# A change to a kernel

A Trainium2 kernel in raw Bass. Each change is traced through the code before it is run; then its result is given, and at the end why.

## The inputs

From the reference program:

~~~python
kernel_name = 'mk_macaron_d1_jaxref_r4_83dea8'
~~~

The reference program's inputs, by name, type and shape:

~~~text
L0_attn_x: float32 [4, 512, 512]
L0_attn_qkv_w: float32 [16, 48]
L0_attn_conv_w0: float32 [8, 1, 3, 3]
L0_attn_conv_b0: float32 [8]
L0_attn_conv_w1: float32 [8, 1, 3, 3]
L0_attn_conv_b1: float32 [8]
L0_attn_proj_w: float32 [16, 16]
L0_attn_proj_b: float32 [16]
L0_attn_ln_w: float32 [16]
L0_attn_ln_b: float32 [16]
L0_ffn_w12: float32 [8, 512, 512]
L0_ffn_w3: float32 [8, 512, 256]
L0_ffn_router_w: float32 [8, 512]
L0_ffn_expert_bias: float32 [8]
L0_ffn_sw1: float32 [2048, 512]
L0_ffn_sw2: float32 [2048, 512]
L0_ffn_sw3: float32 [512, 2048]
~~~

## The kernel

This version passes the check below. Parts that the changes do not touch are left out, as marked.

~~~python
from contextlib import ExitStack
import concourse.bass as bass
from concourse import mybir
ALU = mybir.AluOpType
ACT = mybir.ActivationFunctionType
AX = mybir.AxisListType
F32 = mybir.dt.float32
BF16 = mybir.dt.bfloat16
I32 = mybir.dt.int32
P = 128
EPS = 1e-5
class Count:
    def __init__(self, sem):
        self.sem = sem
# ... lines 15 to 28 left out
def macaron(nc, x, wall, rwT, ebias, qkvw, projw, projb, convw, convb, lnw, lnb, out):
    ROWS, D = x.shape
    NDC = D // P
    E = rwT.shape[1]
    NU = (wall.shape[0] - 1) // 2
    WW = wall.shape[2]
    HC = 256
    KT = HC // P
    NT = ROWS // P
    IMG = 512
    TI = IMG // P
    IMAGES = ROWS // IMG
    NB = (2 * ROWS + E * (P - 1)) // P
    C = qkvw.shape[0]
    H = C // 2
    WL = 8
    NTOK = WL * WL
    PL = NTOK * H
    HALVES = 2 * IMAGES
# ... lines 48 to 52 left out
    UNIT = NU * KT
    UNITS = 2 * IMAGES
    SLOTS_ALL = UNITS * UNIT
    ROUTED_AT = (UNIT + 7, 7 * UNIT + 4)
    assert W3OFF + KT * D == WW and NB == 39 and UNIT == 16 and NU == E and NT == 16
# ... lines 58 to 68 left out
    with ctx:
# ... lines 70 to 110 left out
        conv_tmp = sb("conv_tmp", [P, WL * (WL - 1) * H])
# ... lines 112 to 116 left out
        def S(name):
            if name not in sems:
                sems[name] = Count(ctx.enter_context(nc.semaphore(name)))
            return sems[name]
# ... lines 121 to 130 left out
        def words(at, n, dt=F32):
            a = region[:, at:at + n]
            return a if dt == F32 else a.bitcast(dt)
        def T(q):
            return rows[:, q, :]
# ... lines 136 to 145 left out
        logit3 = T(8)[:, D // 2:D // 2 + 8 * 3 * E].rearrange("p (t e) -> p t e", t=8)
# ... lines 147 to 157 left out
        def chunk(s):
            return order_of(s // UNIT)[s % UNIT // KT]
# ... lines 160 to 163 left out
        for ex in range(E):
            at = 2 * ex + 3 if ex < E - 1 else UNIT + 4
# ... lines 166 to 177 left out
        def raw_wait(e, kind, n):
            if n >= NU:
                e.wait_ge(S(f"expert_loaded{n - NU}").sem, 16)
            elif kind != "down":
# ... lines 182 to 225 left out
        def load_gu(e, s):
            u, m = s // UNIT, s % UNIT // KT + 2
            w = order_of(u)[m]
            if u == 1:
                e.wait_ge(S(f"split_stored{w % 2}").sem, 16 * NU // 2)
            e.wait_ge(S("h_u").sem, s + 1)
            e.dma_start(wb[:, w % 2, :, 0:GU], wsplit[w, :, :, 0:GU]).then_inc(S(f"gu_loaded{w % 2}").sem, 16)
        def load_down(e, s):
            u, m = s // UNIT, s % UNIT // KT + 2
            w = order_of(u)[m]
            e.wait_ge(S("h_d").sem, 4 * (s + 1))
            e.dma_start(wb[:, w % 2, :, GU:WW], wsplit[w, :, :, GU:WW]).then_inc(S(f"down_loaded{w % 2}").sem, 16)
        def reload_after(s):
            return s >= UNIT and s % 2 == 1 and s % UNIT < UNIT - 2 * KT
        def tile_slot(n):
            return TILE_SLOT[n]
        def row_of(n):
            t = n % NT
            return slice(t * P, (t + 1) * P)
        def crossed(e, n):
            e.wait_ge(S(f"p_xt{n % 4}").sem, 16 * (n // 4 + 1))
        def kept(e, n):
            e.wait_ge(S(f"p_kept{n % 4}").sem, 16 * (n // 4 + 1))
        class Prep:
            def __init__(self, n):
                self.n, self.f, self.i, self.tt = n, n // NT, n % NT // TI, n % TI
                self.j = n - NT
# ... lines 253 to 258 stand in the diff
                self.xr = T(base + self.q) if self.f else T((0, 1, 2, 3, 6, 7)[n % 6])
# ... lines 260 to 266 stand in the diff
                last = self.n - (4 if self.j >= 4 or self.n < 6 else 2)
                if self.low_rows and self.j < 4:
                    evacuated(e, 3)
                elif last >= 0:
                    e.wait_ge(S("p_third").sem, last + 1)
                    kept(e, last)
                    crossed(e, last)
            def sp_load(self, e):
                n = self.n
                if not self.f:
                    if n >= 6:
                        e.wait_ge(S("side_made").sem, piece("third", n - 6))
                    e.dma_start(self.xr, x[row_of(n), :]).then_inc(S(f"x_loaded{n % 6}").sem, 16)
                    return
                if self.tt == 0:
                    e.wait_ge(S("t_stored").sem, HALF_MOVES * (2 * self.i + 2))
                if self.low_rows:
                    evacuated(e, 3 + self.i)
                self.parts_free(e)
                e.dma_start(self.xr, x1d[row_of(n), :]).then_inc(S(f"p_rows{self.tt}").sem, 16)
                if self.j >= 4:
                    e.wait_ge(S("side_made").sem, piece("third", n - 4))
                e.dma_start(self.xc, attd[row_of(n), :]).then_inc(S(f"p_rows{self.tt}").sem, 16)
            def sp_store(self, e):
# ... lines 291 to 293 left out
            def sp_cross(self, e):
# ... lines 295 to 300 left out
                if self.f and self.tt == 0 and self.i < IMAGES - 1:
                    e.wait_ge(S("h_u").sem, UNIT * (self.i + 2 + 1))
# ... lines 303 to 338 left out
                if self.f:
                    e.wait_ge(S(f"p_x2st{self.tt}").sem, 16 * (self.j // 4 + 1))
                e.activation(self.parts[:, 0:D], self.xc, ACT.Copy).then_inc(S("p_hi").sem, 1)
            def vec_low(self, e):
                e.wait_ge(S("p_hi").sem, self.n + 1)
                e.tensor_tensor(self.parts[:, D:2 * D], self.xc, self.parts[:, 0:D], ALU.subtract).then_inc(S("p_lo").sem, 1)
            def vec_rest(self, e):
                e.wait_ge(S("p_hi").sem, self.n + 1)
                if self.low_by_vec:
                    e.wait_ge(S("p_lo").sem, self.n + 1)
                e.tensor_tensor(self.xc, self.xc, self.parts[:, 0:D], ALU.subtract).then_inc(S("p_rest").sem, 1)
            def act_low(self, e):
                e.wait_ge(S("p_rest").sem, self.n + 1)
                e.activation(self.parts[:, D:2 * D], self.xc, ACT.Copy).then_inc(S("p_lo").sem, 1)
            def vec_third(self, e):
                e.wait_ge(S("p_rest").sem, self.n + 1)
                e.wait_ge(S("p_lo").sem, self.n + 1)
                e.tensor_tensor(self.third, self.xc, self.parts[:, D:2 * D], ALU.subtract).then_inc(S("p_third").sem, 1)
            def pe_third(self, e, ps):
                if self.n == 0:
                    e.wait_ge(S("identb_ready").sem, 1)
                e.wait_ge(S("p_third").sem, self.n + 1)
                for c in range(NDC):
                    cols = slice(c * P, (c + 1) * P)
# ... lines 363 to 369 stand in the diff
                if self.n == 0:
                    e.wait_ge(S("router_parts").sem, 1)
                crossed(e, self.n)
                e.wait_ge(S("side_read").sem, piece("third", self.n))
                for c in range(NDC):
                    for k, part in enumerate((self.to[:, 0, c, self.cols], self.to[:, 1, c, self.cols], self.xT3[:, c * P:(c + 1) * P])):
                        m = e.matmul(ps[:, 0:3 * E], part, rw3[:, c].rearrange("p k e -> p (k e)"),
                                     start=(c == 0 and k == 0), stop=(c == NDC - 1 and k == 2))
                m.then_inc(S("side_made").sem, 1)
            def act_logits(self, e, ps):
                if self.n >= 8:
                    e.wait_ge(S("p_logit").sem, self.n // 4 - 1)
                e.activation(logit3[:, self.n % 8, :], ps[:, 0:3 * E], ACT.Copy).then_inc(S("side_read").sem, 1)
        def vec_logits(e, g):
            e.wait_ge(S("side_read").sem, piece("logits", 4 * g + 3))
            four = slice(4 * (g % 2), 4 * (g % 2) + 4)
            at = 4 * g % NT
            e.tensor_reduce(scores[:, at:at + 4, :], logit3[:, four, :].rearrange("p t (k e) -> p t e k", k=3), AX.X,
                            ALU.add).then_inc(S("p_logit").sem, 1)
        def vec_router(e):
            e.wait_ge(S("router_loaded").sem, 16)
            for k in range(3):
                if k:
                    e.wait_ge(S("router_part").sem, 2 * k - 1)
                    e.tensor_tensor(rw[:], rw[:], rw3[:, :, k - 1, :], ALU.subtract).then_inc(S("router_part").sem, 1)
                    e.wait_ge(S("router_part").sem, 2 * k)
                e.tensor_copy(rw3[:, :, k, :], rw[:]).then_inc(S("router_part" if k < 2 else "router_parts").sem, 1)
        def row_stats(e, o, row, q, name):
            o.sync()
            o.do(e.bn_stats(stats[:, q, :], row))
            o.sync()
            o.do(e.bn_aggr(mv[:, q, :], stats[:, q, :]))
            o.sync()
            e.tensor_scalar(mv[:, q, 1:2], mv[:, q, 1:2], EPS, None, ALU.add).then_inc(S(name).sem, 1)
        def pool_root(e, q, var, root, n):
            e.wait_ge(S(var).sem, n + 1)
            e.tensor_tensor(rstd[:, q, :], mv[:, q, 1:2], nhalf[:], ALU.pow).then_inc(S(root).sem, 1)
        EVACS = [(UNIT, 0, x, x1p, False), (ROUTED_AT[0], 1, x, x1p, False), (2 * UNIT, 1, x1p, x1d, True),
                 (3 * UNIT, 2, x1p, x1d, True), (4 * UNIT, 3, x1p, x1d, True), (5 * UNIT, 0, x2d, x2p, False),
                 (6 * UNIT, 1, x2d, x2p, False), (7 * UNIT, 2, x2d, x2p, False), (ROUTED_AT[1], 3, x2d, x2p, False),
                 (8 * UNIT, 3, None, out, False)]
        EV_AT = [ev[0] for ev in EVACS]
# ... lines 412 to 418 stand in the diff
                self.v = v
                self.end, self.i, self.src, self.dst, self.ln = EVACS[v]
                self.k = sum(ev[4] for ev in EVACS[:v])
            def tile(self, tt):
                return T((5, 8, 2, 6)[tt] if self.v == LAST else tt)
            def rows(self, tt):
                return slice(self.i * IMG + tt * P, self.i * IMG + (tt + 1) * P)
            def sp_load(self, e):
                v = self.v
                if v == 0:
                    e.wait_ge(S("side_made").sem, piece("third", NT - 1))
                elif v in (2, 3):
                    combined(e, NT // 2 * (v - 1))
                else:
                    evacuated(e, v - 1)
                if 4 <= v < 8:
                    for n in range(NT + 4 * (v - 4) + 2, NT + 4 * (v - 3)):
                        kept(e, n)
                        crossed(e, n)
                        e.wait_ge(S("side_made").sem, piece("third", n))
                for tt in range(TI):
                    e.dma_start(T(tt), self.src[self.rows(tt), :]).then_inc(S(f"ev_x{tt}").sem, 16)
            def vec_sum(self, e, o):
                v = self.v
                for tt in range(TI):
                    t = self.tile(tt)
                    if v == LAST:
                        e.wait_ge(S("c_sum").sem, 2 * NT - TI + tt + 1)
# ... lines 447 to 451 left out
                if self.ln:
                    for tt in range(TI):
                        e.wait_ge(S("ev").sem, 4 * v + tt + 1)
                        row_stats(e, o, T(tt), 4 + tt, "ev_var")
            def pool_rstd(self, e):
                for tt in range(TI):
                    pool_root(e, 4 + tt, "ev_var", "ev_rstd", 4 * self.k + tt)
            def vec_norm(self, e):
                for tt in range(TI):
                    e.wait_ge(S("ev_rstd").sem, 4 * self.k + tt + 1)
                    e.wait_ge(S(f"ev_stored{tt}").sem, EV_STORED[self.v] - 16)
                    e.tensor_scalar(T(tt), T(tt), mv[:, 4 + tt, 0:1], rstd[:, 4 + tt, :], ALU.subtract,
                                    ALU.mult).then_inc(S("ev_ln").sem, 1)
            def sp_store(self, e):
                for tt in range(TI):
                    e.wait_ge(S("ev").sem, 4 * self.v + tt + 1)
                    e.dma_start(self.dst[self.rows(tt), :], self.tile(tt)).then_inc(S(f"ev_stored{tt}").sem, 16)
            def sp_store_ln(self, e):
                for tt in range(TI):
                    e.wait_ge(S("ev_ln").sem, 4 * self.k + tt + 1)
                    e.dma_start(xln2[self.rows(tt), :], T(tt)).then_inc(S(f"ev_stored{tt}").sem, 16)
        def evacuated(e, v):
            for tt in range(TI):
                e.wait_ge(S(f"ev_stored{tt}").sem, EV_STORED[v])
        WAYS = 3
        KEPT = 2 * NT - TI
        def combine_stores(m):
            return 2 if m < TI else 1 if m < KEPT else 0
        def stored_value(m):
            return 16 * sum(combine_stores(k) for k in range(m % WAYS, m + 1, WAYS))
# ... lines 482 to 484 left out
        class Combine:
            def __init__(self, m):
                self.m, self.f, self.q = m, m // NT, m % WAYS
                self.t = m % NT
                self.i = self.t // TI
                self.ln = m < TI
                self.a, self.b, self.r = (T(3 * self.q + k) for k in range(3))
                if m == 2 * NT - 1:
                    self.r = T(6)
# ... lines 494 to 498 left out
            def free(self, e):
# ... lines 500 to 502 left out
                elif self.m == 2 * NT - 1:
# ... lines 504 to 551 left out
        CHOSEN, WEIGHTS, PLACED = 19, 6, 41
        def advance(routing, n):
            for _ in range(n):
                next(routing)
        def pe_ranks(e, f, ps):
# ... lines 557 to 559 left out
            e.matmul(ps[:, P:P + NT * E], ones[:], msum, start=True, stop=True,
                     skip_group_check=True).then_inc(S("side_made").sem, 1)
        def act_ranks(e, f, ps):
            e.activation(ranked, ps[:, 0:2 * P], ACT.Copy).then_inc(S("side_read").sem, 1)
        def vec_list(e, o, f, k):
# ... lines 565 to 567 left out
            e.wait_ge(S("side_made").sem, piece("list", f, 0) if k else piece("ranks", f))
# ... lines 569 to 580 left out
        def pe_list(e, f, k, ps):
# ... lines 582 to 584 left out
            m.then_inc(S("side_made").sem, 1)
        def vec_idx(e, o, f):
            e.wait_ge(S("side_read").sem, piece("list", f, 1))
# ... lines 588 to 592 left out
        def route(e, o, f):
            at = 0
            small = []
            for shape in ((NT, E),) * 6 + ((NT + 1, E),) + ((NT, 1),) * 6 + ((E, 1),) * 2 + ((NB, E), (NB, 1)):
# ... lines 597 to 599 left out
                small.append(a.rearrange("p (a b) -> p a b", a=shape[0]) if shape[1] > 1 else a)
# ... lines 601 to 658 left out
            e.wait_ge(S("side_read").sem, piece("ranks", f))
# ... lines 660 to 699 left out
        def bias_product(e, ps):
            e.wait_ge(c_in.sem, CONSTS)
            e.matmul(ps[0:1, 0:64], cbcol[0:64, :], projf[0:64, :], start=True, stop=True).then_inc(S("side_made").sem, 1)
# ... lines 703 to 708 left out
        def attention_constants(e, o):
# ... lines 710 to 721 left out
            e.wait_ge(S("side_read").sem, piece("bias", 0))
# ... lines 723 to 726 left out
            o.do(e.tensor_tensor(wproj[:, :, 1, :], wproj[:, :, 0, :], lw[:][:, None, :].to_broadcast(full), ALU.mult))
            b4 = brow.rearrange("p (g t s c) -> p g t s c", g=4, t=4, s=2)
            yield from centre(b4[0:1, 0, :, 0, :], pbf[0:1, :].rearrange("p (t c) -> p t c", t=4), 1, mean4[0:1, :])
            o.do(e.tensor_tensor(b4[0:1, 0, :, 1, :], b4[0:1, 0, :, 0, :],
                                 lw[0:1, :][:, None, :].to_broadcast([1, 4, C]), ALU.mult))
            o.sync()
            yield
            for g in range(1, 4):
                o.do(e.tensor_copy(brow[0:1, g * P:(g + 1) * P], brow[0:1, 0:P]))
            o.sync()
            yield
            src = brow
            for q in range(3):
                o.do(e.tensor_copy(bpart[q][0:1, :], src[0:1, :]))
                o.sync()
                yield
                if q < 2:
                    o.do(e.tensor_tensor(brest[0:1, :], src[0:1, :], bpart[q][0:1, :], ALU.subtract))
                    o.sync()
                    yield
                    src = brest
            e.engine_nop().then_inc(S("bias_parts").sem, 1)
            yield
        HALF_MOVES = 16 * 8
# ... lines 751 to 757 stand in the diff
        NORM_SLOT = [b + 2 for b in B_SLOT[:-1]] + [B_SLOT[-1] + 2]
        OUT_AT = [((n + 2, 0), (n + 2, 1)) for n in NORM_SLOT[:-1]] + [((NORM_SLOT[-1] + 1, 4), (NORM_SLOT[-1] + 1, 5))]
# ... lines 760 to 783 stand in the diff
        SUM_SLOT = [TILE[4 * g + 3][LOGITS][0] + 1 for g in range(2 * IMAGES)]
        LIST_SLOT = [s + 4 for s in ROUTE_SLOT]
# ... lines 786 to 792 stand in the diff
            d, b, end = D_SLOT[h], B_SLOT[h], h == HALVES - 1
            PIECES += [(d - 2, m, "turn", h, m) for m in range(2)]
            PIECES += [((d - 2, 2), (d - 2, 5), (d - 1, 2), (d - 1, 5))[k] + ("qkv", h, k) for k in range(PAIRS)]
            PIECES += [(b, 4 + m, "back", h, m) for m in range(2)]
            PIECES += [(b + 1, 1 + 2 * k, "proj", h, k) for k in range(2)]
            PIECES += [OUT_AT[h][m] + ("out", h, m) for m in range(2)]
        PIECES.sort(key=lambda p: p[:2])
        PIECE_NO = {p[2:]: k for k, p in enumerate(PIECES)}
        def pieces_at(s, pos):
            return [(k, p[2:]) for k, p in enumerate(PIECES) if p[:2] == (s, pos)]
        def piece(kind, n, m=0):
            return PIECE_NO[kind, n, m] + 1
        def both(k):
            return k >= 0 and PIECES[k][2] in ("qkv", "proj")
        def pieces_before(s):
            return sum(p[0] < s for p in PIECES)
        WORKS = [("scores", 0, x) for x in range(4)] + [("max", 0, 0)] + [("scores", 1, x) for x in range(4)] + [
            ("max", 1, 0), ("sums", 0, 0)] + [("values", 0, x) for x in range(4)] + [("sums", 1, 0)] + [
            ("values", 1, x) for x in range(4)] + [("merge", 0, 0)]
        SHARE = {"scores": (1.3, 3.5), "values": (1.4, 3.6), "max": (1.5,), "sums": (0.7, 1.3), "merge": (2.8,)}
        PE_SHARE = {"third": 0.3, "logits": 0.5, "turn": 0.7, "qkv": 0.7, "back": 0.7, "proj": 1.2, "out": 0.7}
        def share(w):
            kind, r, x = w
# ... lines 816 to 822 stand in the diff
        COMBINE_SLOT = [ROUTED_AT[0] + 1 + 2 * (m // 3) + m % 3 // 2 for m in range(8)]
        COMBINE_SLOT += [2 * UNIT + 3 + m for m in range(8)]
        COMBINE_SLOT += [ROUTED_AT[1] + 2 * (m // 3) + m % 3 // 2 for m in range(NT)]
        WORK_SLOT = []
        for h, (d, b) in enumerate(zip(D_SLOT, B_SLOT)):
            left = [spare(h, s) for s in range(d, b)]
            rate = sum(left) / sum(share(w) for w in WORKS)
            at, room, done = d, left[0], 0.0
            WORK_SLOT.append({})
            for w in WORKS:
                cost = share(w) * rate
                while done + cost / 2 > room and at < b - 1:
                    at += 1
                    room += left[at - d]
                done += cost
                WORK_SLOT[-1][w] = at
        EXP_SLOT = [[at["max", r, 0] + 1 for r in range(2)] for at in WORK_SLOT]
        CONV_SLOT = EXP_SLOT
        def works_at(h, s):
            return [w for w in WORKS if WORK_SLOT[h][w] == s]
        class Half:
            def __init__(self, h):
                self.h, self.b = h, h // 2
                q = h % 2
# ... lines 847 to 863 left out
            def sp_load(self, e):
# ... lines 865 to 867 left out
                else:
                    e.wait_ge(S("side_made").sem, piece("out", h - 2, 1))
# ... lines 870 to 876 left out
            def sp_reload(self, e):
                e.wait_ge(S("side_made").sem, piece("qkv", min(self.h + 1, HALVES - 1), PAIRS - 1))
# ... lines 879 to 881 left out
            def sp_store(self, e):
                e.wait_ge(S("side_read").sem, piece("out", self.h, 1))
# ... lines 884 to 886 left out
            def pe_turn(self, e, m, ps):
# ... lines 888 to 892 left out
                mm.then_inc(S("side_made").sem, 1)
            def act_turn(self, e, m, ps):
                if m == 0:
                    if self.h >= 2:
                        e.wait_ge(S("t_out").sem, self.h - 1)
                    elif self.h == 0:
                        e.wait_ge(S("x3_kept").sem, 16)
                e.activation(self.tok[:, m * 512:(m + 1) * 512], ps[:], ACT.Copy).then_inc(S("side_read").sem, 1)
            def pe_qkv(self, e, k, ps):
                e.wait_ge(S("side_read").sem, piece("turn", self.h, k // 2))
# ... lines 903 to 908 left out
                mm.then_inc(S("side_made").sem, 1)
# ... lines 910 to 936 left out
            def vec_work(self, e, o, kind, r, k):
                h = self.h
                two = slice(k * 2 * P // 2, (k + 1) * 2 * P // 2)
                if kind == "scores":
                    if r == 0 and k == 0:
                        e.wait_ge(S("side_read").sem, piece("qkv", h, PAIRS - 1))
# ... lines 943 to 948 left out
                elif kind == "max":
# ... lines 950 to 955 left out
                elif kind == "sums":
# ... lines 957 to 961 left out
                elif kind == "values":
# ... lines 963 to 966 left out
                else:
# ... lines 968 to 972 left out
                    e.wait_ge(S("t_cv").sem, 2 * h + 2)
# ... lines 974 to 983 left out
            def pool_conv(self, e, o, r):
# ... lines 985 to 988 left out
                t = conv_tmp[:].rearrange("p (w b c) -> p w b c", w=WL, b=n)
# ... lines 990 to 993 left out
                for tap, a, b in ((0, slice(1, WL), slice(0, n)), (2, slice(0, n), slice(1, WL))):
# ... lines 995 to 1000 left out
                    else:
                        ins.then_inc(S("t_cv").sem, 1)
            def pe_back(self, e, m, ps):
# ... lines 1004 to 1008 left out
                mm.then_inc(S("side_made").sem, 1)
            def act_back(self, e, m, ps):
                e.activation(self.back[:, m * 512:(m + 1) * 512], ps[:], ACT.Copy).then_inc(S("side_read").sem, 1)
            def pe_proj(self, e, k, ps):
                if self.h == 0 and k == 0:
                    e.wait_ge(S("bias_moved").sem, 96)
                e.wait_ge(S("side_read").sem, piece("back", self.h, k))
# ... lines 1016 to 1024 left out
                mm.then_inc(S("side_made").sem, 1)
# ... lines 1026 to 1038 left out
            def vec_spread(self, e, o):
                e.wait_ge(S("side_read").sem, piece("proj", self.h, 1))
# ... lines 1041 to 1057 left out
            def pe_out(self, e, m, ps):
# ... lines 1059 to 1063 left out
                mm.then_inc(S("side_made").sem, 1)
# ... lines 1065 to 1067 left out
        def preps(s, stage):
            return [Prep(n) for n in range(2 * NT) if TILE[n][stage] == s]
        def combines(s):
            return [Combine(m) for m in range(2 * NT) if COMBINE_SLOT[m] == s]
        def evac_after(s):
            return [Evac(v) for v, at in enumerate(EV_AT) if at == s and s not in ROUTED_AT]
        def evac_ln_at(s):
            return [Evac(v) for v, at in enumerate(EV_AT) if at + 1 == s and EVACS[v][4]]
        at = [R_QKV]
# ... lines 1077 to 1090 left out
        with nc.Block() as blk:
            @blk.sync
            def _(e):
                for n in range(4):
                    Prep(n).sp_load(e)
                def load(dst, src):
                    e.dma_start(dst, src).then_inc(c_in.sem, 16)
                def const_load(k):
# ... lines 1099 to 1103 left out
                    elif 1 <= k <= 8:
                        t = k - 1
                        part = slice(C * t, C * t + C)
                        j = t % 4
                        w6 = wqkv[part, :].rearrange("p (a n) -> p a n", a=6)
                        q6 = qkvw.rearrange("p (a c) -> p a c", a=6)
                        e.dma_start(w6[:, 0, j:4 * H:4], q6[:, 0, :], allow_slow_non_contiguous=True).then_inc(c_in.sem, 16)
                        load(w6[:, 1:6, H * j:H * j + H], q6[:, 1:6, :])
                        load(projf[part, C * j:C * j + C], projw)
                    elif k == 9:
                        load(pbf[0:1, :], projb[:, 0:64])
                        load(cbcol, convb)
                def slot(s):
                    for p in preps(s, LOADED):
                        p.sp_load(e)
                    for v in range(LAST):
                        if s == EV_LOAD[v]:
                            Evac(v).sp_load(e)
                    for ev in evac_after(s):
                        ev.sp_store(e)
                    for ev in evac_ln_at(s):
                        ev.sp_store_ln(e)
                    for c in combines(s):
                        c.sp_store(e)
                    for c in combines(s + 1):
                        if c.m % NT >= WAYS:
# ... lines 1130 to 1136 stand in the diff
                        for n in range(4, 6):
                            Prep(n).sp_load(e)
                        for n in range(4):
                            Prep(n).sp_keep(e)
                        load_raw(e, NU)
                    if s == UNIT:
                        for n in range(NT - 4, NT):
                            crossed(e, n)
                        e.wait_ge(S("h_u").sem, UNIT)
                        e.dma_start(xT[0][:], wide(0)).then_inc(S("x_moved").sem, 16)
                        e.dma_start(xT3d, wide(WIDE)).then_inc(S("x3_kept").sem, 16)
                    if s == 2 * UNIT + 1:
                        e.wait_ge(S("x3_kept").sem, 16)
                        e.wait_ge(S("h_u").sem, 2 * UNIT)
                        e.dma_start(xT[1][:], xT3d).then_inc(S("x_moved").sem, 16)
                    if 0 <= s < UNIT and s % 2 == 0:
                        store_split(e, s // 2)
                    for n in raws_at(s):
                        load_raw(e, n)
                    if s >= CONST_SLOT:
                        for k in (2 * (s - CONST_SLOT) - 1, 2 * (s - CONST_SLOT)):
                            const_load(k)
                    if s == BIAS_SLOT + len(BIAS_STEPS):
                        bias_move(e)
                    for h in range(HALVES):
# ... lines 1162 to 1196 left out
            def _(e):
                expert = {}
                e.wait_ge(S("ident_ready").sem, 1)
                def products(ps, s, gu, name, between):
                    w, k, xt = chunk(s), s % 2, XT_READ[s // UNIT]
# ... lines 1202 to 1211 left out
                def down(s, tt):
                    w, k = chunk(s), s % 2
                    first, last = s == 0 or s in EV_AT, s + 1 in EV_AT
                    if first and s:
                        e.wait_ge(S("ev").sem, 4 * EV_AT.index(s) + tt + 1)
                    if s in ROUTED_AT and tt >= 2:
                        e.wait_ge(S("r_yo").sem, NB * (ROUTED_AT.index(s) + 1))
                    for i, (wp, hp) in enumerate(PASSES):
                        at = W3OFF + k * D
                        m = e.matmul(psD[tt][:], hs[:, s % 2, hp, tt * P:(tt + 1) * P], wb[:, w % 2, wp, at:at + D],
                                     start=(first and i == 0), stop=(last and i == 2))
                    m.then_inc(S("h_d").sem, 1)
                def down_ready(s):
                    e.wait_ge(S("h_lo").sem, s + 1)
                    if s % 2 == 0:
                        if s < UNIT:
                            e.wait_ge(S("w_low").sem, split_done("down", chunk(s)))
                        elif s % UNIT >= 2 * KT:
                            q, v = chunk_loaded(s // UNIT, s % UNIT // KT)
                            e.wait_ge(S(f"down_loaded{q}").sem, v)
                def sides(s, pos):
                    for k, (kind, n, m) in pieces_at(s, pos):
# ... lines 1234 to 1236 left out
                        elif k >= 2:
                            e.wait_ge(S("side_read").sem, k - 1)
                        if kind == "third":
                            Prep(n).pe_third(e, ps)
                        elif kind == "logits":
                            Prep(n).pe_logits(e, ps)
                        elif kind == "ranks":
                            pe_ranks(e, n, ps)
                        elif kind == "list":
                            pe_list(e, n, m, ps)
                        elif kind == "bias":
                            bias_product(e, ps)
                        elif kind == "turn":
                            Half(n).pe_turn(e, m, ps)
                        elif kind == "qkv":
                            Half(n).pe_qkv(e, m, ps)
                        elif kind == "back":
                            Half(n).pe_back(e, m, ps)
                        elif kind == "proj":
# ... lines 1256 to 1258 left out
                def slot(s):
                    u = s // UNIT
# ... lines 1261 to 1264 left out
                    if s % UNIT == 0:
# ... lines 1266 to 1269 left out
                    if s % 2 == 0:
                        if s < UNIT:
                            e.wait_ge(S("w_low").sem, split_done("gu" if s else "g", chunk(s)))
                        elif s % UNIT >= 2 * KT:
                            q, v = chunk_loaded(u, s % UNIT // KT)
# ... lines 1275 to 1277 left out
                    elif s:
# ... lines 1279 to 1299 left out
                def flush(s):
                    down_ready(s)
                    for tt in range(TI):
# ... lines 1303 to 1365 left out
            def _(e):
# ... lines 1367 to 1369 left out
                def sides(s, pos):
                    for k, (kind, n, m) in pieces_at(s, pos):
                        ps = side if both(k) else psS[k % 2]
                        e.wait_ge(S("side_made").sem, k + 1)
                        if kind == "third":
                            Prep(n).act_third(e, ps)
                        elif kind == "logits":
                            Prep(n).act_logits(e, ps)
                        elif kind == "ranks":
                            act_ranks(e, n, ps)
                        elif kind == "list":
                            e.activation(lists[:, m, :], ps[:, 0:2 * NB], ACT.Copy).then_inc(S("side_read").sem, 1)
                        elif kind == "bias":
                            e.activation(bprod[0:1, :], ps[0:1, 0:64], ACT.Copy).then_inc(S("side_read").sem, 1)
                        elif kind == "turn":
                            Half(n).act_turn(e, m, ps)
                        elif kind == "qkv":
                            Half(n).act_qkv(e, m, ps)
                        elif kind == "back":
                            Half(n).act_back(e, m, ps)
                        elif kind == "proj":
                            Half(n).act_proj(e, m, ps)
                        else:
                            Half(n).act_out(e, m, ps)
                def slot(s):
                    sides(s, 0)
                    if s >= 0:
                        if s >= 2:
                            e.wait_ge(S("h_lo").sem, s - 1)
                        e.wait_ge(S("h_g").sem, s + 1)
# ... lines 1400 to 1405 stand in the diff
                    if s >= 0:
                        e.wait_ge(S("h_mul").sem, s + 1)
                        if s >= 2:
                            e.wait_ge(S("h_d").sem, 4 * (s - 1))
                        e.activation(hs[:, s % 2, 0, :], sgh[:, s % 2, :], ACT.Copy).then_inc(S("h_hi").sem, 1)
                        if reload_after(s):
                            load_gu(e, s)
                    for p in preps(s, NORMED):
                        if p.by_act:
                            p.act_norm(e)
                    for p in preps(s, HIGH):
# ... lines 1417 to 1424 stand in the diff
                    sides(s, 4)
                    for h in range(HALVES):
                        if s == NORM_SLOT[h]:
                            Half(h).act_root(e)
                        for r in range(2):
                            if s == EXP_SLOT[h][r]:
                                Half(h).act_exp(e, r)
                    sides(s, 5)
                    for f in range(2):
                        if s == SIGMOID_SLOT[f]:
                            e.wait_ge(S("p_logit").sem, 4 * (f + 1))
                            e.activation(scores[:], scores[:], ACT.Sigmoid).then_inc(S("p_sc").sem, 1)
                def routed(f):
                    def hidden(k):
                        e.wait_ge(S("r_h").sem, NB * f + k + 1)
                        if k >= 2:
                            e.wait_ge(S("r_mul").sem, NB * f + k - 1)
                        e.activation(sg[k % 2], psH[k % 2][:, 0:HC], ACT.Silu).then_inc(S("r_silu").sem, 1)
                        e.wait_ge(S("r_mul").sem, NB * f + k + 1)
                        if k >= 2:
                            e.wait_ge(S("r_HT").sem, NB * f + k - 1)
                        e.activation(hb[k % 2][:, 0, :], hf[k % 2], ACT.Copy).then_inc(S("r_hbh").sem, 1)
                    def result(k):
# ... lines 1448 to 1461 left out
            def _(e):
# ... lines 1463 to 1497 left out
                def slot(s):
# ... lines 1499 to 1506 left out
                    for p in preps(s, STATS):
# ... lines 1508 to 1519 left out
                    for h in range(HALVES):
# ... lines 1521 to 1525 left out
                for s in range(START, SLOTS_ALL):
                    if s in ROUTED_AT:
                        f = ROUTED_AT.index(s)
                        for k in range(RX, NB):
                            gather_rows(f, k)
                        for m in range(WAYS):
                            Combine(NT * f + m).pool_gather(e)
                    slot(s)
            @blk.vector
            def _(e):
                o = Own(e, own["dve"])
                e.wait_ge(S("ident_ready").sem, 1)
                routing = [None, None]
                def slot(s):
                    if s >= 0:
                        e.wait_ge(S("h_silu").sem, s + 1)
                        e.wait_ge(S("h_u").sem, s + 1)
                        e.tensor_tensor(sgh[:, s % 2, :], psU[:], sgh[:, s % 2, :], ALU.mult).then_inc(S("h_mul").sem, 1)
                    if s in ROUTED_AT:
                        e.wait_ge(S("h_hi").sem, s + 1)
                        e.tensor_tensor(hs[:, s % 2, 1, :], sgh[:, s % 2, :], hs[:, s % 2, 0, :],
                                        ALU.subtract).then_inc(S("h_lo").sem, 1)
                    for ev in evac_after(s):
                        ev.vec_sum(e, o)
# ... lines 1550 to 1555 stand in the diff
                    for ev in evac_ln_at(s):
                        ev.vec_norm(e)
                    for p in preps(s, STATS):
                        p.vec_stats(e, o)
                    for p in preps(s, NORMED):
                        if TILE[p.n][STATS] == s:
                            p.vec_norm(e)
                    for c in combines(s):
                        c.vec_sum(e, o)
                    for c in combines(s):
                        if c.ln:
                            c.vec_norm(e)
                    for p in preps(s - 1, HIGH):
                        if p.n < 4:
                            p.vec_low(e)
                    if s == 0:
                        vec_router(e)
                    if s >= 0:
# ... lines 1574 to 1592 stand in the diff
                    for f in range(2):
                        k = s - ROUTE_SLOT[f]
                        if k == 0:
                            if f == 0:
# ... lines 1597 to 1603 stand in the diff
                            vec_idx(e, o, f)
                    if s == BIAS_SLOT:
                        routing.append(attention_constants(e, o))
                    if BIAS_SLOT <= s < BIAS_SLOT + len(BIAS_STEPS):
                        advance(routing[2], BIAS_STEPS[s - BIAS_SLOT])
                    for h in range(HALVES):
                        if s == NORM_SLOT[h]:
                            Half(h).vec_spread(e, o)
                    for h in range(HALVES):
                        for kind, r, k in works_at(h, s):
                            Half(h).vec_work(e, o, kind, r, k)
# ... lines 1615 to 1620 stand in the diff
                        e.wait_ge(S("r_silu").sem, NB * f + k + 1)
                        if k >= 2:
                            e.wait_ge(S("r_hbl").sem, NB * f + k - 1)
                        e.tensor_tensor(hf[k % 2], psH[k % 2][:, HC:2 * HC], sg[k % 2], ALU.mult).then_inc(
                            S("r_mul").sem, 1)
                        e.wait_ge(S("r_hbh").sem, NB * f + k + 1)
                        e.tensor_tensor(hb[k % 2][:, 1, :], hf[k % 2], hb[k % 2][:, 0, :],
                                        ALU.subtract).then_inc(S("r_hbl").sem, 1)
                    def hidden_T(k):
                        e.wait_ge(S("r_HT").sem, NB * f + k + 1)
                        if k >= 2:
                            e.wait_ge(S("r_y").sem, NB * f + k - 1)
                        e.tensor_copy(hT[k % 2].rearrange("p a k n -> p (a k n)"), psHT).then_inc(S("r_hT").sem, 1)
                    for k in range(NB):
                        if k:
                            hidden_T(k - 1)
                        hidden(k)
                    hidden_T(NB - 1)
                for s in range(START, SLOTS_ALL):
                    if s in ROUTED_AT:
                        routed(ROUTED_AT.index(s))
                    slot(s)
                Evac(LAST).vec_sum(e, o)
def kernel(L0_attn_x, L0_attn_qkv_w, L0_attn_conv_w0, L0_attn_conv_b0, L0_attn_conv_w1, L0_attn_conv_b1, L0_attn_proj_w,
# ... lines 1645 to 1650 left out
    B, R, D = L0_attn_x.shape
    E = L0_ffn_w12.shape[0]
    NU = L0_ffn_sw1.shape[0] // 256
# ... lines 1654 to 1662 left out
    arrays = {
        "x": A(L0_attn_x).reshape(B * R, D),
        "wall": np.concatenate([np.stack([wsh, wrt], 1).reshape(2 * NU, P, -1), wsh[:1]], 0),
        "rwT": A(L0_ffn_router_w).T,
# ... lines 1667 to 1670 left out
        "convw": np.concatenate([A(L0_attn_conv_w0)[:, 0, 1, :].T, A(L0_attn_conv_w1)[:, 0, :, 1].T], 1),
# ... lines 1672 to 1682 left out
~~~

## The check

Each version is built for the chip and then run in the instruction-level simulator with its race detector on. The run must end, and the outputs must be finite and agree with the reference within bounds. A version can fail by a data race, a semaphore race, a deadlock, NaN or inf, wrong values, a read of memory that it has not written, or a refusal by the build. The simulator fills memory that was never written with NaN and refuses most reads of bytes that still belong to an earlier tile.

## Change 1, to the kernel above

~~~diff
--- before.py
+++ after.py
@@ -253,6 +253,7 @@
                 self.q = n % 2
                 self.v = (0, 1, 8, 9)[n % 4]
                 self.by_act = n < 4 or NT <= n < 2 * NT - TI
+                self.late = NT <= n < 2 * NT - TI
                 self.low_by_vec = n < 4 or n >= 2 * NT - TI
                 self.low_rows = self.f and self.tt >= 2
                 base = 0 if self.low_rows else 4
@@ -260,7 +261,7 @@
                 self.xc = T(base + 2 + self.q) if self.f else self.xr
                 self.parts = words((n - 2) * D, D, BF16) if n in (2, 3) else T(base + self.q).bitcast(BF16)
                 self.third = self.xc[:, 0:D // 2].bitcast(BF16)
-                self.xT3 = T(8).bitcast(BF16)[:, 0:D]
+                self.xT3 = (conv_tmp[:, 0:D // 2] if n >= 2 * NT - TI and n % 2 else T(8)[:, 0:D // 2]).bitcast(BF16)
                 self.to = XT[IMAGES * self.f + self.i]
                 self.cols = slice(self.tt * P, (self.tt + 1) * P)
             def parts_free(self, e):
@@ -363,7 +364,10 @@
                     m = e.transpose(ps.bitcast(BF16)[:, cols], self.third[:, cols], identb[:])
                 m.then_inc(S("side_made").sem, 1)
             def act_third(self, e, ps):
-                if self.n:
+                if self.n > 2 * NT - TI:
+                    e.wait_ge(S("t_cv").sem, 2 * HALVES)
+                    e.wait_ge(S("side_made").sem, piece("logits", self.n - 2))
+                elif self.n:
                     e.wait_ge(S("side_made").sem, piece("logits", self.n - 1))
                 e.activation(self.xT3, ps.bitcast(BF16)[:, 0:D], ACT.Copy).then_inc(S("side_read").sem, 1)
             def pe_logits(self, e, ps):
@@ -412,7 +416,7 @@
         EV_STORED = [16 * (v + 1 + sum(ev[4] for ev in EVACS[:v + 1])) for v in range(len(EVACS))]
         EV_LOAD = [at - 5 for at in EV_AT]
         EV_LOAD[0], EV_LOAD[1], EV_LOAD[2], EV_LOAD[5], EV_LOAD[6], EV_LOAD[8] = (
-            UNIT - 2, EV_AT[1] - 4, EV_AT[2] - 2, EV_AT[5] - 4, EV_AT[6] - 3, EV_AT[8] - 3)
+            UNIT - 2, EV_AT[1] - 4, EV_AT[2] - 2, EV_AT[5] - 3, EV_AT[6] - 2, EV_AT[8] - 3)
         LAST = len(EVACS) - 1
         class Evac:
             def __init__(self, v):
@@ -751,7 +755,7 @@
         PAIRS = WL // 2
         BIAS_SLOT, BIAS_STEPS = UNIT - 4, (4, 4, 4, 3)
         CONST_SLOT = 1
-        LOADED, STATS, NORMED, HIGH, THIRD, TURNED, LOGITS = range(7)
+        LOADED, STATS, NORMED, HIGH, LOW, TURNED, LOGITS = range(7)
         D_SLOT = [ROUTED_AT[0] + 6 + 35 * h // 4 for h in range(HALVES)]
         LOAD_SLOT = [ROUTED_AT[0] + 1, ROUTED_AT[0] + 5] + [d - 4 for d in D_SLOT[2:]]
         B_SLOT = D_SLOT[1:] + [D_SLOT[-1] + 8]
@@ -760,24 +764,24 @@
         TILE = []
         for n in range(NT):
             at = n - 7 if n < 4 else n - 4
-            third, turned, logits_at = at + 2, (at + 3, 2), (at + 3, 5)
+            low, turned, logits_at = at + 2, (at + 3, 2), (at + 3, 5)
             if n < 4:
                 at = n - 7
-                third = (0, 0, 1, 1)[n]
+                low = at + 1
                 turned = ((1, 3), (2, 0), (2, 4), (3, 1))[n]
                 logits_at = ((1, 5), (2, 2), (2, 5), (3, 2))[n]
             elif n == 4:
                 turned, logits_at = (3, 3), (3, 5)
-            TILE.append((n - 5 if n >= 6 else None, at, at + 1, at + 1 if n < 4 else at + 2, third, turned, logits_at))
+            TILE.append((n - 5 if n >= 6 else None, at, at + 1, at + 1 if n < 4 else at + 2, low, turned, logits_at))
         for i in range(IMAGES):
             ready = OUT_AT[2 * i + 1][1][0] + 1
             if i < IMAGES - 1:
                 for at in (ready + 1, ready + 2, ready + 3, ready + 4):
-                    TILE.append((at - 1, at, at + 1, at + 2, at + 2, (at + 3, 2), (at + 3, 5)))
+                    TILE.append((at - 1, at, at + 1, at + 2, at + 3, (at + 4, 2), (at + 4, 5)))
             else:
                 for at in (ready + 1, ready + 2):
-                    TILE.append((at - 1, at, at, at + 1, at + 1, (at + 2, 1), (at + 2, 3)))
-                    TILE.append((at - 1, at, at, at + 1, at + 1, (at + 2, 4), (at + 2, 5)))
+                    TILE.append((at - 1, at, at, at + 1, at + 1, (at + 2, 2), (at + 2, 4)))
+                    TILE.append((at - 1, at, at, at + 1, at + 1, (at + 2, 3), (at + 2, 5)))
         START = TILE[0][STATS]
         SIGMOID_SLOT = [TILE[NT * f + NT - 1][LOGITS][0] for f in range(2)]
         ROUTE_SLOT = SIGMOID_SLOT
@@ -786,7 +790,7 @@
         assert all(LIST_SLOT[f] + 3 < ROUTED_AT[f] for f in range(2))
         PIECES = [t[TURNED] + ("third", n, 0) for n, t in enumerate(TILE)]
         PIECES += [t[LOGITS] + ("logits", n, 0) for n, t in enumerate(TILE)]
-        PIECES += [(ROUTE_SLOT[f] + 2 - f, 0 if f == 0 else 3, "ranks", f, 0) for f in range(2)]
+        PIECES += [(ROUTE_SLOT[f] + 2, 0, "ranks", f, 0) for f in range(2)]
         PIECES += [(LIST_SLOT[f] + 1 + k, 4, "list", f, k) for f in range(2) for k in range(2)]
         PIECES += [(BIAS_SLOT - 1, 5, "bias", 0, 0)]
         for h in range(HALVES):
@@ -816,7 +820,7 @@
             return SHARE[kind][(x if kind in ("scores", "values") else r) % len(SHARE[kind])]
         def spare(h, s):
             left = 7.5 - 0.8 + sum(PE_SHARE.get(p[2], 1.0) for p in PIECES if p[0] == s)
-            left -= sum(2.2 * (t[STATS] == s) + 0.6 * (t[NORMED] == s) + 1.4 * (t[HIGH] == s) for t in TILE)
+            left -= sum(2.2 * (t[STATS] == s) + 0.6 * (t[NORMED] == s) + 0.7 * (t[HIGH] == s) + 0.7 * (t[LOW] == s) for t in TILE)
             left -= 7.0 * (s in NORM_SLOT) + 2.8 * (s in EV_AT)
             left -= sum((1.5 + 2.0 * (m < TI)) * (at == s) for m, at in enumerate(COMBINE_SLOT))
             return max(left, 0.5)
@@ -1130,7 +1134,7 @@
                             c.sp_load(e)
                     for p in preps(s, NORMED):
                         p.sp_store(e)
-                    for p in preps(s, HIGH):
+                    for p in preps(s, LOW):
                         p.sp_cross(e)
                     if s == -1:
                         load_raw(e, 1)
@@ -1400,6 +1404,9 @@
                         e.activation(sgh[:, s % 2, :], psG[:], ACT.Silu).then_inc(S("h_silu").sem, 1)
                         if s >= 2 and reload_after(s - 2):
                             load_down(e, s - 2)
+                    for p in preps(s, LOW):
+                        if p.late:
+                            p.act_low(e)
                     sides(s, 1)
                     sides(s, 2)
                     sides(s, 3)
@@ -1417,8 +1424,8 @@
                         p.act_high(e)
                     for kind, n in splits_at(s)[:1]:
                         act_split(e, kind, n)
-                    for p in preps(s, HIGH):
-                        if not p.low_by_vec:
+                    for p in preps(s, LOW):
+                        if not p.low_by_vec and not p.late:
                             p.act_low(e)
                     for kind, n in splits_at(s)[1:]:
                         act_split(e, kind, n)
@@ -1550,6 +1557,9 @@
                     for g in range(2 * IMAGES):
                         if s == SUM_SLOT[g] and g % 4 < 3:
                             vec_logits(e, g)
+                    for p in preps(s, LOW):
+                        if p.late:
+                            p.vec_third(e)
                     for p in preps(s, NORMED):
                         if TILE[p.n][STATS] < s:
                             p.vec_norm(e)
@@ -1574,19 +1584,20 @@
                         for p in preps(s, HIGH):
                             if p.low_by_vec:
                                 p.vec_low(e)
-                        for p in preps(s, HIGH):
-                            p.vec_rest(e)
+                        for p in preps(s, LOW):
+                            if not p.late:
+                                p.vec_rest(e)
                     for kind, n in splits_at(s)[:1]:
                         vec_split(e, kind, n)
                     if s >= 0:
-                        for p in preps(s, HIGH):
-                            p.vec_third(e)
+                        for p in preps(s, LOW):
+                            if not p.late:
+                                p.vec_third(e)
                     for kind, n in splits_at(s)[1:]:
                         vec_split(e, kind, n)
-                    for p in preps(s, THIRD):
-                        if p.n < 4:
-                            p.vec_rest(e)
-                            p.vec_third(e)
+                    for n in (0, 1) if s == 0 else (2, 3) if s == 1 else ():
+                        Prep(n).vec_rest(e)
+                        Prep(n).vec_third(e)
                     for f in range(2):
                         if s == ROUTE_SLOT[f]:
                             vec_logits(e, 4 * f + 3)
@@ -1597,7 +1608,8 @@
                                 e.wait_ge(c_in.sem, CONSTS)
                             routing[f] = route(e, o, f)
                         if 0 <= k <= 3:
-                            advance(routing[f], (CHOSEN, WEIGHTS, PLACED // 2, PLACED - PLACED // 2)[k])
+                            first = 8 if f else CHOSEN
+                            advance(routing[f], (first, CHOSEN + WEIGHTS - first, PLACED // 2, PLACED - PLACED // 2)[k])
                         if 0 <= s - LIST_SLOT[f] <= 1:
                             vec_list(e, o, f, s - LIST_SLOT[f])
                         if s == LIST_SLOT[f] + 3:
@@ -1615,6 +1627,9 @@
                     for h in range(HALVES):
                         if s == NORM_SLOT[h]:
                             Half(h).vec_finish(e, o)
+                    for p in preps(s, HIGH):
+                        if p.late:
+                            p.vec_rest(e)
                 def routed(f):
                     Evac(8 if f else 1).vec_sum(e, o)
                     def hidden(k):
~~~

### Trace

**Step 1. Hunks in order.**
- `Prep.late` is true for n = 16..27.
- `xT3` becomes `conv_tmp[:, 0:D // 2]` for n = 29 and 31, else T(8).
- `act_third` for n > 28 waits `t_cv` ≥ 2*HALVES and logits n-2.
- EV_LOAD[5] and EV_LOAD[6] move one slot later.
- Stage index THIRD becomes LOW.
- The TILE tables change: late tiles get LOW at+3 and PE pieces at+4. The last four tiles get order third, third, logits, logits.
- The f=1 "ranks" piece moves to (ROUTE_SLOT+2, 0).
- `spare` splits 1.4 into 0.7 + 0.7, which moves WORK_SLOT.
- `sp_cross` runs at LOW.
- ACT runs late `act_low` before `sides(s, 1)`.
- DVE runs late `vec_third` early in LOW, and late `vec_rest` at the end of HIGH. Tiles 0..3 get a literal loop.
- Route steps for f=1 become 8, 17, 20, 21.

**Step 2. Slot numbers.** ROUTED_AT = (23, 116). D_SLOT = 29, 37, 46, 55, 64, 72, 81, 90. B_SLOT = 37, 46, 55, 64, 72, 81, 90, 98. NORM_SLOT = 39, 48, 57, 66, 74, 83, 92, 100. OUT_AT[1], [3], [5], [7] lie in slots 50, 68, 85, 101. Late `at` values are 52..55, 70..73 and 87..90. The last image has 103 (n=28, 29) and 104 (n=30, 31).

**Step 3. Early tiles.** LOW for n=0..3 is at+1, that is -6..-3, equal to HIGH. The `s >= 0` LOW loops never see them, and the literal loop gives 0, 1 in slot 0 and 2, 3 in slot 1, as the old THIRD table (0,0,1,1) did. For n=4..15, LOW = at+2 = HIGH, so nothing moves. No tile is lost or doubled.

**Step 4. A late tile, n=19 (at=55).** HIGH is 57, LOW is 58, PE is 59. `act_high` runs in slot 57. `vec_rest` at DVE's end of 57 waits `p_hi` ≥ 20. `act_low` in ACT slot 58 waits `p_rest` ≥ 20, and `vec_third` in DVE slot 58 waits `p_rest` and `p_lo` ≥ 20. Could counts slip between tiles? On DVE the order is rest(n), third(n), rest(n+1); on ACT it is low(n), high(n+1). Each counter rises in n order. At the hand-over of `p_lo` from ACT to DVE, DVE has already waited for n=27's count in `vec_third(27)` before `vec_low(28)`. The counts hold.

**Step 5. Does this chain form a cycle?** `act_low(18)` in ACT slot 57 needs the end of DVE slot 56. The end of DVE slot 57 needs `vec_finish`, which needs `act_root` in ACT slot 57. That follows `act_low(18)`, `sides` and `act_high(19)`. The third piece (57,2) is n=17, whose `vec_third` is in DVE slot 56. Nothing there needs the end of DVE slot 57. DVE `vec_third(18)` in slot 57 follows `h_mul` and waits only for ACT's early `act_low`. The order is acyclic.

**Step 6. Tile reuse.** Within one image, rows sit in T(4), T(5), T(0), T(1) and xc in T(6), T(7), T(2), T(3), so no two tiles share. The next image's load waits `p_third`, kept, crossed and third of n-4. Low rows also wait `evacuated(e, 3 + self.i)`. A slot's delay is covered by semaphores, not by timing.

**Step 7. Evacuation loads.** v=5 waits third 22 and 23. Third 23 is at (77,2), and the load is at 80-3 = 77. The old 76 would have had SP waiting a slot ahead. v=6: third 27 is at (94,2) and the load is at 94. v=4: the load is at 59 and third 19 is at (59,2). Could SP's wait in slot 59 block PE before that piece? Cross 19 was issued in slot 58, and the ACT queue reloads the weights. v=7: the load is at 107, after third 31 at (106,3). This closes on the printed lines; `sp_cross`'s middle is left out.

**Step 8. Cross target.** The first tile of image i waits `h_u` ≥ 16*(i+3): 48 at slot 55, 64 at slot 73, 80 at slot 90. Last crosses are in slots 58, 76, 93 and 105, before units at 64, 80, 96 and 112. `pe_logits` still waits `crossed`.

**Step 9. xT3 alternation.** Pieces at 105 are third 28 (pos 2), third 29 (3), logits 28 (4), logits 29 (5); 106 repeats with 30, 31. n=28 takes the `elif` and waits logits 27 before T(8). n=29 writes conv_tmp. n=30 waits logits 28 before T(8), and n=31 waits logits 29 before conv_tmp. Every awaited piece precedes its waiter in PIECES, so no deadlock. `side_made` is on the last matmul, and the Trainium skill, in "TensorE: Matmul & The Clock Gate", says matmuls complete in program order. The write-after-read is closed.

**Step 10. conv_tmp.** Is it large enough? C = 16 from the eight partition parts of wqkv, so H = 8 and the width is 56*8 = 448 words. D = 512 is the last dimension of `L0_attn_x`, so D//2 = 256 fits and gives 512 bf16. Who else uses it? `pool_conv` writes it and its final instruction increments `t_cv`. The merge waits 2h+2, so there are two per half and 16 in all. `2 * HALVES` = 16 is reachable, and the last conv lies before slot 98. n=31 is behind n=29 on ACT. The matmul reads what ACT wrote, after `side_read` ≥ third n. Some pool_conv lines are left out. T(8)'s logit words start at D//2, apart from xT3.

**Step 11. PSUM pieces.** psS[k % 2] follows the sorted index, with the wait `side_read` ≥ k-1. Two adjacent thirds use different buffers, and logits 28 waits for the ACT read of third 28. Indices are recomputed everywhere through `piece`. `logit3` holds eight tiles; n=28 needs `p_logit` ≥ 6, and group 5 is summed in slot 78.

**Step 12. Routing.** For f=1, slots 106 and 107 advance 8 and 17, total 25, the same total as 19+6. Ranks at (108,0) comes after DVE slot 107, where step 19 is passed. The wait for `piece("ranks", 1)` falls in slot 108's advance, as for f=0, where ranks is also at position 0 of that slot. Lists at (111,4) and (112,4) are unmoved. A ranks piece left in slot 107 pos 3 would have been tighter, so the move and the split agree.

**Step 13. WORK_SLOT.** The danger: "sums 0" placed in the slot of "max 0" would wait for an exp one slot later. Half 7: left = 3.9, 7.9, 0.5, 6.8, 8.9, 6.7, 3.9, 6.7, sum 45.3, rate 0.964. max 0 at 9.98 is slot 91; max 1 at 20.7 is 94; sums 1 at 32.3 is 95, with exp 1 at 95 on ACT before its slot ends. Half 3: rate 1.255, max 0 in 58, max 1 in 59, sums 0 in 60, sums 1 in 62. Half 5: rate 1.134, max 0 in 75, max 1 in 76 or 77, sums 1 in 78. Half 4: 65, 68, 69. Halves 2 and 6: max 0 in 47/82, max 1 in 50/85, sums 1 at 51 or later/86 or later. None falls too early.

**Step 14. Weighing.** No fault was found. The riskiest new access is ACT's write of conv_tmp for n=29, closed by `e.wait_ge(S("t_cv").sem, 2 * HALVES)`; its reuse at n=31 is closed by the logits 29 wait. Left-out users of conv_tmp and left-out SP waits remain the doubt. The forecast is a pass.

Verdict before the run: it passes the check (chance of passing: 84 in 100).

### Result

The version passed the check.

## Why change 1 passed

A near version deadlocked:

~~~text
DeadlockException: Deadlock detected!
simulate(): machine quiescent with 17 timeline(s) still parked — deadlock:
  core 0 I-18243: parked on SemWait { wait: SyncWait { sync_type: semaphore, id: 126, ant_name: Some("side_made"), wait_mode: sem_ge_imm, wait_value: Some(118), wait_reg: None }, receive_overhead_ns: 4 }
  core 0 I-19923: parked on SemWait { wait: SyncWait { sync_type: semaphore, id: 209, ant_name: Some("h_hi"), wait_mode: sem_ge_imm, wait_value: Some(79), wait_reg: None }, receive_overhead_ns: 35 }
[cut]
~~~

From that version to this one:

~~~diff
--- before.py
+++ after.py
@@ -417,5 +417,5 @@
         EV_LOAD = [at - 5 for at in EV_AT]
         EV_LOAD[0], EV_LOAD[1], EV_LOAD[2], EV_LOAD[5], EV_LOAD[6], EV_LOAD[8] = (
-            UNIT - 2, EV_AT[1] - 4, EV_AT[2] - 2, EV_AT[5] - 4, EV_AT[6] - 3, EV_AT[8] - 3)
+            UNIT - 2, EV_AT[1] - 4, EV_AT[2] - 2, EV_AT[5] - 3, EV_AT[6] - 2, EV_AT[8] - 3)
         LAST = len(EVACS) - 1
         class Evac:
~~~

The easiest place to break is SP's own queue. `sp_cross` now runs at `LOW`. For n=23 (at = 73) that is slot 76, and for n=27 (at = 90) it is slot 93. `Evac.sp_load` waits `crossed(e, n)` for n = 22, 23 when v=5 and for n = 26, 27 when v=6.

Within one SP slot the evacuation load stands before `for p in preps(s, LOW): p.sp_cross(e)`. The near version had `EV_AT[5] - 4` = 76, so SP waited for a cross that it would issue only later in that slot. `EV_AT[5] - 3` = 77 and `EV_AT[6] - 2` = 94 put each load one slot after the cross.

The message fits. Counting `PIECES` through slot 77 gives 118, and the last is logits 23 at (77, 5). Its `pe_logits` waits `crossed`, so the `side_made` ≥ 118 wait never ends. ACT then likely stays in slot 77, and `h_hi` ≥ 79, slot 78's count, is parked too. SP's own wait is in the cut part. The v=6 case (load 93, cross 93) has the same shape, but the run stopped before it. The deciding rule comes from the code: a queue cannot pass a wait that only its own later instruction meets.

On a chip. No chip run of this version is shown, and a pass in the simulator leaves that open.

The trace in hindsight. The forecast was right. Step 7 decided it with steps 2 and 8: load 77 after cross 76, and load 94 after cross 93. Step 7 was thin. It said the old 76 left "SP waiting a slot ahead", but did not say that SP would wait for a cross issued later in its own slot, and it compared loads with third pieces for v=5 and 6. Step 14 then ranked `conv_tmp` as riskiest. Steps 7, 10 and 12 leaned on left-out lines of `sp_cross`, `pool_conv` and `route`. The pass settles those doubts for the simulator only.

To carry over. When a change moves a DMA to a later software-pipeline slot, find every wait on its semaphore in the same issuing queue and check, slot by slot and in the order inside the slot, that the DMA is issued before the wait.
